# A change to a kernel

A Trainium2 kernel in raw Bass. Each change is traced through the code before it is run; then its result is given, and at the end why.

## The inputs

The reference program's inputs, by name, type and shape:

~~~text
x: float32 [128, 128, 128]
adj: float32 [128, 128, 128]
nodemask: float32 [128, 128]
L0_gnn_W1: float32 [5, 128, 256]
L0_gnn_b1: float32 [5, 256]
L0_gnn_W2: float32 [5, 256, 128]
L0_gnn_b2: float32 [5, 128]
L0_gnn_fusion_w: float32 [5]
L0_ffn_Wg: float32 [8, 128]
L0_ffn_bg: float32 [8]
L0_ffn_W1: float32 [8, 512, 128]
L0_ffn_b1: float32 [8, 512]
L0_ffn_W2: float32 [8, 128, 512]
L0_ffn_b2: float32 [8, 128]
L1_gnn_W: float32 [128, 128]
L1_gnn_b: float32 [128]
L1_ffn_sW1: float32 [128, 128]
L1_ffn_sb1: float32 [128]
L1_ffn_sW2: float32 [128, 128]
L1_ffn_sb2: float32 [128]
L1_ffn_sW3: float32 [128, 128]
L1_ffn_sb3: float32 [128]
L1_ffn_eW1: float32 [4, 128, 128]
L1_ffn_eb1: float32 [4, 128]
L1_ffn_eW2: float32 [4, 128, 64]
L1_ffn_eb2: float32 [4, 64]
L1_ffn_eW3: float32 [4, 64, 128]
L1_ffn_eb3: float32 [4, 128]
L1_ffn_gW: float32 [128, 4]
L1_ffn_gb: float32 [4]
~~~

## The kernel

This version passes the check below. Parts that the changes do not touch are left out, as marked.

~~~python
import numpy as np
import concourse.bass as bass
from concourse import mybir
from contextlib import ExitStack
F32 = mybir.dt.float32
F16 = mybir.dt.float16
F32R = mybir.dt.float32r
I32 = mybir.dt.int32
U16 = mybir.dt.uint16
ALU = mybir.AluOpType
ACT = mybir.ActivationFunctionType
AX = mybir.AxisListType
P = 128
B = 128
N = P
D = P
R = 4
W = R * P
GROUPS = [list(range(25)), [0, 1, 2, 3, 4, 5, 6, 7, 8], [0, 9, 10, 11, 12, 13, 14], [6, 7, 8, 12, 13, 14],
          [3, 4, 5, 9, 10, 11]]
GN = [len(g) for g in GROUPS]
GPT = [P // n for n in GN]
GB = [-(-(-(-B // k)) // R) for k in GPT]
GOFF = [sum(GN[:g]) for g in range(len(GROUPS))]
GR = sum(GN)
NGB = sum(GB)
GHID = 256
E0 = 8
H0 = 512
HC = H0 // P
TILE = 512
NT = (2 * B * N + E0 * (TILE - 1)) // TILE
NTP = NT + NT % 2
TB = 8
NCOL = NTP * R
WW = HC * P + HC * D
EW = WW + HC + 2
E1 = 4
KV = 97
GWID = GHID + 2 * D + 2 + D
BIG = -3.0e38
CODE = 1024
def consts():
    i = np.arange(P)
    ident = np.eye(P, dtype=np.float32)
    sel = np.zeros((GR, P), np.float32)
    for g, nodes in enumerate(GROUPS):
        for n, node in enumerate(nodes):
            sel[GOFF[g] + n, node] = 1
    before = (i[:, None] < i[None, :]).astype(np.float32)
    b8 = (np.arange(E0)[None, :] < np.arange(E0)[:, None]).astype(np.float32)
    cf = np.concatenate([
        ident,
        np.broadcast_to(np.arange(E0, 0, -1, dtype=np.float32), (P, E0)),
        np.broadcast_to(b8.reshape(1, -1), (P, E0 * E0)),
        np.broadcast_to(np.arange(P, dtype=np.float32), (P, P)),
        i[:, None].astype(np.float32),
        np.broadcast_to(np.arange(NTP, dtype=np.float32), (P, NTP)),
        (i[:, None] + P * i[None, :] + CODE).astype(np.uint16).view(np.float16).astype(np.float32),
    ], axis=1)
    ch = np.concatenate([
        before, np.ones((P, P), np.float32),
        np.broadcast_to(np.arange(P, dtype=np.float32), (P, P)),
        np.broadcast_to(np.arange(NCOL, dtype=np.float32), (P, NCOL)),
    ], axis=1).astype(np.float16)
    selp = np.zeros((2 * R * E1, R, 2, P), np.float32)
    for k in range(R):
        for e in range(E1):
            selp[k * E1 + e::R * E1, k, e // 2, (e % 2) * 64:(e % 2) * 64 + 64] = 1
    return cf, ch, sel, selp
CF_ID, CF_PRI, CF_B8, CF_T, CF_P, CF_J = 0, P, P + E0, P + E0 + E0 * E0, 2 * P + E0 + E0 * E0, 2 * P + E0 + E0 * E0 + 1
CF_C = CF_J + NTP
CF_W = CF_C + B
CH_U, CH_1, CH_I, CH_H = 0, P, 2 * P, 3 * P
CH_W = 3 * P + NCOL
def build(nc, x_tok, x_grp, a_grp, w_grp, fus, wg, bg, w_exp, a_t, w_gcn, b_gcn, mask_t,
          w_s, b_s, e_w1, e_w2, e_w3, b_e, b_out, gw, gb, cf_d, ch_d, sel_d, selp_d, out):
    xln_d = nc.dram_tensor("xln_scratch", (B * N, D), F32, kind="Internal").ap()
    y_d = nc.dram_tensor("expert_rows_scratch", (NTP * TILE, D), F32, kind="Internal").ap()
    c_d = [nc.dram_tensor(f"group_rows_scratch{g}", (GB[g] * R * GPT[g] * GN[g], D), F32, kind="Internal").ap()
           for g in range(len(GROUPS))]
    top = ExitStack()
    with top:
        def alloc(ctx, name, shape, dt=F32):
            return ctx.enter_context(nc.sbuf_tensor(name, shape, dt))
        def bank(ctx, name, shape, dt=F32):
            return ctx.enter_context(nc.psum_tensor(name, shape, dt))
        def sem(name):
            return top.enter_context(nc.semaphore(name))
# ... lines 90 to 122 left out
        xtok = alloc(top, "xtok", [P, B, D])
        cf = alloc(top, "cf", [P, CF_W])
        ch = alloc(top, "ch", [P, CH_W], F16)
        mhalf = alloc(top, "mhalf", [P, 2 * R])
        ident = cf[:, CF_ID:CF_ID + P]
        pos_i = alloc(top, "pos_i", [P, 2, B], I32)
        prob = alloc(top, "prob", [P, 2, B])
        dis = alloc(top, "dis", [P, B])
        ids = alloc(top, "ids", [P, NCOL], I32)
        texp = alloc(top, "texp", [P, NTP], I32)
        x_loaded = sem("x_loaded")
        half_set = sem("half_set")
        passed = sem("passed")
        with ExitStack() as ctx:
# ... lines 137 to 198 left out
            with nc.Block() as block:
                @block.sync
                def _(sp):
                    sp.dma_start(cf[:, :], cf_d).then_inc(c_loaded, 16)
                    sp.dma_start(ch[:, :], ch_d).then_inc(c_loaded, 16)
                    sp.dma_start(fw[:, :], fus).then_inc(c_loaded, 16)
                    def load(j):
                        sp.dma_start(xg[j % 2][:, :, :], x_grp[j]).then_inc(loaded[j % 2], 16)
                        sp.dma_start(ar[j % 2][:, :, :], a_grp[j]).then_inc(loaded[j % 2], 16)
                    def store(j):
                        g, b = batch_of[j]
                        rows = GPT[g] * GN[g]
                        dst = c_d[g][b * R * rows:(b + 1) * R * rows, :].rearrange("(k r) d -> r k d", r=rows)
                        sp.wait_ge(orl_ready, j + 1)
                        sp.dma_start(dst, orl[j % 2][0:rows, :, :]).then_inc(stored[j % 2], 16)
                    load(0)
                    load(1)
                    for j in range(NGB + 3):
                        if j >= 3:
                            store(j - 3)
                        if j < NGB:
                            if j >= 2:
                                sp.wait_ge(z_done, j - 1)
                            sp.dma_start(wj[j % 2][:, :], w_grp[j]).then_inc(w_loaded[j % 2], 16)
                        if j % 2 == 0 and j < NGB:
                            n = B * j // NGB, B * (j + 2) // NGB
                            sp.dma_start(xtok[:, n[0]:n[1], :], x_tok[:, n[0]:n[1], :]).then_inc(x_loaded, 16)
                        if j + 2 < NGB:
                            sp.wait_ge(xs_ready, j + 1)
                            sp.wait_ge(ah_ready, j + 1)
                            load(j + 2)
                    sp.wait_ge(stored[0], 16 * (NGB // 2) + 1)
                    sp.wait_ge(stored[1], 16 * (NGB // 2) + 1)
                    sp.wait_ge(x_loaded, 16 * (NGB // 2))
                @block.gpsimd
                def _(pool):
                    nc.gpsimd.memset(mhalf[:, :], -0.5).then_inc(half_set, 1)
                    pool.wait_ge(half_set, 1)
                    pool.wait_ge(c_loaded, 48)
                    plus = ident.unsqueeze(1).to_broadcast([P, R, P])
                    def body(i, p, first, middle, back):
                        j = i + p
                        if first:
                            pool.wait_ge(loaded[p], 16 * i + 32)
                            if middle:
                                pool.wait_ge(y_done, j)
                            nc.gpsimd.tensor_tensor(ag[p][:, :, :], ar[p][:, :, :], plus, ALU.add)\
                              .then_inc(ag_ready, 1)
                            pool.wait_ge(pre_ready, j + 1)
                            nc.gpsimd.tensor_tensor(root[p][:, :], pre[p][:, :], mhalf[:, :], ALU.pow)\
                              .then_inc(root_done, 1)
                            if back:
                                pool.wait_ge(o_done, j - 1)
                            nc.gpsimd.tensor_tensor(ah[p][:, :, :], ar[p][:, :, :], plus, ALU.add)\
                              .then_inc(ah_ready, 1)
                    turns3(pool, NGB, body)
                @block.scalar
                def _(act):
                    act.sem_inc(stored[0], 1)
                    act.sem_inc(stored[1], 1)
                    act.wait_ge(fus_s, 2)
                    nc.scalar.activation(fe[:, :], fe[:, :], ACT.Exp).then_inc(fus_exp, 1)
                    def body(i, p, first, middle, back):
                        j = i + p
                        q = 1 - p
                        if middle:
                            act.wait_ge(t_done, j)
                            nc.scalar.activation(yt[:, :], p_t[:, :, :].rearrange("p r d -> p (r d)"), ACT.Copy)\
                              .then_inc(yt_ready, 1)
                            for c in range(2):
                                act.wait_ge(h_done, 2 * j + c - 1)
                                nc.scalar.activation(ht[:, c, :], p_h[c][:, :], ACT.Relu,
                                                     bias=wj[q][:, GHID + 2 * D + c:GHID + 2 * D + c + 1])\
                                  .then_inc(ht_ready, 1)
                        if back:
                            act.wait_ge(os_ready, j)
                            act.wait_ge(stored[p], 8 * i - 15)
                            nc.scalar.activation(orl[p][:, :, :], os_[p][:, :, :], ACT.Relu).then_inc(orl_ready, 1)
                    turns3(act, NGB, body)
                @block.tensor
                def _(pe):
                    def body(i, p, first, middle, back):
                        j = i + p
                        q = 1 - p
                        if middle:
                            pe.wait_ge(xs_ready, j)
                            for k in range(R):
                                last = nc.tensor.matmul(p_y[:, k, :], ag[q][:, k, :], xs[q][:, k, :],
                                                        start=True, stop=True)
                            last.then_inc(y_done, 1)
                        if back:
                            pe.wait_ge(ht_ready, 2 * j - 2)
                            for k in range(R):
                                for c in range(2):
                                    last = nc.tensor.matmul(p_z[:, k, :], ht[:, c, k * P:(k + 1) * P],
                                                            wj[p][:, GHID + c * D:GHID + (c + 1) * D],
                                                            start=(c == 0), stop=(c == 1))
                            last.then_inc(z_done, 1)
                        if first:
                            pe.wait_ge(ag_ready, j + 1)
                            for k in range(R):
                                last = nc.tensor.matmul(p_deg[:, k:k + 1], ag[p][:, k, :], ones[:, :],
                                                        start=True, stop=True)
                            last.then_inc(deg_done, 1)
                        if middle:
                            pe.wait_ge(ys_ready, j)
                            for k in range(R):
                                last = nc.tensor.transpose(p_t[:, k, :], ys[:, k, :], ident)
                            last.then_inc(t_done, 1)
                        if back:
                            pe.wait_ge(zs_ready, j - 1)
                            pe.wait_ge(ah_ready, j - 1)
                            pe.wait_ge(os_ready, j - 1)
                            for k in range(R):
                                last = nc.tensor.matmul(p_o[:, k, :], ah[p][:, k, :], zs[:, k, :],
                                                        start=True, stop=True)
                            last.then_inc(o_done, 1)
                        if middle:
                            pe.wait_ge(w_loaded[q], 8 * i + 16 if p else 8 * i)
                            pe.wait_ge(yt_ready, j)
                            for c in range(2):
                                nc.tensor.matmul(p_h[c][:, :], wj[q][:, c * P:(c + 1) * P], yt[:, :],
                                                 start=True, stop=True).then_inc(h_done, 1)
                    pe.wait_ge(set_, 1)
                    pe.wait_ge(c_loaded, 48)
                    turns3(pe, NGB, body)
                @block.vector
                def _(dve):
# ... lines 327 to 338 left out
                    for g in range(len(GROUPS)):
                        a = sum(GB[:g])
                        last = nc.vector.tensor_copy(wb[:, a:a + GB[g]], fw[:, g:g + 1].to_broadcast([P, GB[g]]))
                    last.then_inc(fus_s, 1)
                    dve.wait_ge(fus_s, 6)
                    dve.sem_inc(os_ready, 1)
                    def body(i, p, first, middle, back):
                        j = i + p
# ... lines 347 to 352 left out
                        if middle:
                            dve.wait_ge(y_done, j)
                            nc.vector.tensor_tensor(ys[:, :, :], p_y[:, :, :],
                                                    dinv[q][:, :].unsqueeze(2).to_broadcast([P, R, D]), ALU.mult)\
                              .then_inc(ys_ready, 1)
                        if first:
                            dve.wait_ge(stat_s, j + 1)
                            dve.sem_inc(passed, 1)
                            for k in range(R):
                                last = nc.vector.bn_aggr(mv[p][:, k, :], st[p][:, k, :])
# ... lines 363 to 365 left out
                        if back:
                            dve.wait_ge(z_done, j - 1)
                            nc.vector.tensor_tensor(zs[:, :, :], p_z[:, :, :],
                                                    dinv[p][:, :].unsqueeze(2).to_broadcast([P, R, D]), ALU.mult)\
                              .then_inc(zs_ready, 1)
                        if first:
                            dve.wait_ge(deg_done, j + 1)
                            nc.vector.tensor_scalar(nz[p][:, :], p_deg[:, 0:R], 0.0, None, ALU.is_equal)\
                              .then_inc(pre_s, 1)
                            dve.wait_ge(pre_s, j + 1)
# ... lines 376 to 379 left out
                        if middle:
                            dve.wait_ge(w_loaded[q], 8 * i + 16 if p else 8 * i)
                            if back:
                                dve.wait_ge(os_ready, j - 1)
# ... lines 384 to 414 left out
        with ExitStack() as ctx:
            RG = 2 * R
            NB = B // RG
# ... lines 418 to 449 left out
            with nc.Block() as block:
                @block.sync
                def _(sp):
                    def load(j, p):
                        for g in range(len(GROUPS)):
                            src = c_d[g][0:B * GN[g], :].rearrange("(b n) d -> n b d", n=GN[g])
                            sp.dma_start(ct[p][GOFF[g]:GOFF[g] + GN[g], :, :], src[:, bass.ds(RG * j, RG), :])\
                              .then_inc(loaded[p], 16)
                    def load_rows(j, p):
                        sp.dma_start(an[p][:, :, :], a_t.rearrange("m b n -> b m n")[:, bass.ds(RG * j, RG), :])\
                          .then_inc(an_loaded[p], 16)
                    def store(j, p):
                        sp.wait_ge(xl_ready, 2 * j + 2)
                        sp.dma_start(xln_d.rearrange("(b n) d -> n b d", n=N)[:, bass.ds(RG * j, RG), :],
                                     xl[p][:, :, :]).then_inc(stored[p], 16)
                    load(0, 0)
                    sp.dma_start(sel[:, :], sel_d).then_inc(c_loaded, 16)
                    sp.dma_start(wgt[:, :], wg).then_inc(c_loaded, 16)
                    sp.dma_start(bgs[:, :], bg).then_inc(c_loaded, 16)
                    load(1, 1)
                    load_rows(0, 0)
                    load_rows(1, 1)
                    with sp.Fori(0, NB - 3, 2) as i:
                        for p in range(2):
                            sp.wait_ge(sel_done, i + p + 1)
                            load(i + p + 2, p)
                            sp.wait_ge(deg_ready, i + p + 1)
                            load_rows(i + p + 2, p)
                            store(i + p, p)
                    store(NB - 2, 0)
                    store(NB - 1, 1)
                    for p in range(2):
                        sp.wait_ge(stored[p], 8 * NB + 1)
                @block.gpsimd
                def _(pool):
                    def roots(j, p):
                        pool.wait_ge(pre_ready, j + 1)
                        nc.gpsimd.tensor_tensor(root[p][:, :], pre[p][:, :], mhalf[:, 0:RG], ALU.pow)\
                          .then_inc(root_done, 1)
                    roots(0, 0)
                    roots(1, 1)
                    with pool.Fori(2, NB - 1, 2) as i:
                        for p in range(2):
                            pool.wait_ge(xl_ready, 2 * (i + p) - 2)
                            roots(i + p, p)
                @block.scalar
                def _(act):
                    def body(i, p, first, second, third, last_):
                        j = i + p
                        if third:
                            act.wait_ge(stored[p], 8 * i - 15)
                            act.wait_ge(nb_ready, j - 1)
                            act.sem_inc(passed, 1)
                            for k in range(RG):
                                ins = nc.scalar.activation(
                                    xl[p][:, k, :],
                                    xtok[:, bass.ds(RG * (j - 2) + k, 1), :].rearrange("p a d -> p (a d)"),
                                    ACT.Identity, scale=root[p][:, k:k + 1], bias=nb[p][:, k:k + 1])
                                if k % R == R - 1:
                                    ins.then_inc(xl_ready, 1)
                            for h in range(2):
                                act.wait_ge(t_done, 2 * j - 3 + h)
                                nc.scalar.activation(xt[:, h, :], p_t[h][:, :, :].rearrange("p r d -> p (r d)"),
                                                     ACT.Copy).then_inc(xt_ready, 1)
                    turns4(act, NB, body)
                @block.tensor
                def _(pe):
                    def body(i, p, first, second, third, last_):
                        j = i + p
                        if first:
                            pe.wait_ge(loaded[p], 40 * i + 80)
                            if third:
                                pe.wait_ge(x1_ready, j - 1)
                            for h in range(2):
                                last = nc.tensor.matmul(
                                    p_sel[p][:, h * R:(h + 1) * R, :].rearrange("p r d -> p (r d)"), sel[:, :],
                                    ct[p][:, h * R:(h + 1) * R, :].rearrange("p r d -> p (r d)"),
                                    start=True, stop=True)
                            last.then_inc(sel_done, 1)
                        if last_:
                            pe.wait_ge(xt_ready, 2 * j - 4)
                            pe.wait_ge(lg_ready, j - 2)
                            for k in range(RG):
                                last = nc.tensor.matmul(p_lg[:, k * E0:(k + 1) * E0],
                                                        xt[:, k // R, (k % R) * P:(k % R + 1) * P], wgt[:, :],
                                                        start=True, stop=True)
                            last.then_inc(lg_done, 1)
                        if third:
                            for h in range(2):
                                pe.wait_ge(xl_ready, 2 * j - 3 + h)
                                for k in range(R):
                                    last = nc.tensor.transpose(p_t[h][:, k, :], xl[p][:, h * R + k, :], ident)
                                last.then_inc(t_done, 1)
                    pe.wait_ge(c_loaded, 48)
                    turns4(pe, NB, body)
                @block.vector
                def _(dve):
                    dve.sem_inc(stored[0], 1)
                    dve.sem_inc(stored[1], 1)
                    dve.sem_inc(lg_ready, 1)
                    dve.wait_ge(c_loaded, 48)
                    def body(i, p, first, second, third, last_):
                        j = i + p
                        q = 1 - p
                        b = j - 1
                        if third:
                            dve.wait_ge(root_done, j - 1)
                            nc.vector.scalar_tensor_tensor(nb[p][:, :], mv[p][:, :, 0], -1.0, root[p][:, :],
                                                           ALU.mult, ALU.mult).then_inc(nb_ready, 1)
                        if second:
                            rows = xtok[:, bass.ds(RG * b, RG), :]
                            dve.wait_ge(sel_done, j)
                            nc.vector.tensor_tensor(rows, rows, p_sel[q][:, :, :], ALU.add).then_inc(x1_ready, 1)
                            dve.wait_ge(x1_ready, j)
                            dve.sem_inc(passed, 1)
                            for k in range(RG):
                                last = nc.vector.bn_stats(st[:, k, :], xtok[:, bass.ds(RG * b + k, 1), :])
                            last.then_inc(stat_s, 1)
                            dve.wait_ge(stat_s, j)
                            dve.sem_inc(passed, 1)
                            for k in range(RG):
                                last = nc.vector.bn_aggr(mv[q][:, k, :], st[:, k, :])
                            last.then_inc(mv_s, 1)
                            dve.wait_ge(mv_s, j)
                            nc.vector.tensor_scalar(pre[q][:, :], mv[q][:, :, 1], 1e-5, None, ALU.add)\
                              .then_inc(pre_ready, 1)
                        if first:
                            dve.wait_ge(an_loaded[p], 8 * i + 16)
                            dve.sem_inc(passed, 1)
                            nc.vector.tensor_reduce(part[:, bass.ds(j, 1), :].rearrange("p a n -> p (a n)"),
                                                    an[p][:, :, :].rearrange("p m n -> p n m"), AX.X, ALU.add)\
                              .then_inc(deg_ready, 1)
                        if last_:
                            dve.wait_ge(lg_done, j - 2)
                            nc.vector.tensor_tensor(lg[:, bass.ds(RG * (j - 3), RG), :],
                                                    p_lg[:, 0:RG * E0].rearrange("p (b e) -> p b e", e=E0),
                                                    bgs[:, :].unsqueeze(1).to_broadcast([P, RG, E0]), ALU.add)\
                              .then_inc(lg_ready, 1)
                    turns4(dve, NB, body)
        with ExitStack() as ctx:
            wide = alloc(ctx, "wide", [P, B, E0])
            deg = alloc(ctx, "deg", [P, N])
            dis_g = alloc(ctx, "dis_g", [P, N])
            mask = [alloc(ctx, f"mask{k}", [P, B, E0]) for k in range(2)]
            top_s = [alloc(ctx, f"top_s{k}", [P, B]) for k in range(2)]
            pm = alloc(ctx, "pm", [P, B])
            dif = alloc(ctx, "dif", [P, B])
            mb = alloc(ctx, "mb", [P, B, E0], F16)
            tot = alloc(ctx, "tot", [P, E0], F16)
            tu = alloc(ctx, "tu", [P, E0, B], F16)
            cnt_i = alloc(ctx, "cnt_i", [P, E0], I32)
            ntl = alloc(ctx, "ntl", [P, E0])
            b8 = alloc(ctx, "b8", [P, E0, E0])
            base = alloc(ctx, "base", [P, E0])
            end = alloc(ctx, "end", [P, E0])
            base_r = alloc(ctx, "base_r", [P, E0])
            posf = alloc(ctx, "posf", [P, E0, B])
            pos_f = alloc(ctx, "pos_f", [P, 2, B])
            lo_i = alloc(ctx, "lo_i", [P, 2, B], I32)
            hi_i = alloc(ctx, "hi_i", [P, 2, B], I32)
            tge = alloc(ctx, "tge", [P, NTP, E0])
            tex = alloc(ctx, "tex", [P, NTP])
            lo_h = alloc(ctx, "lo_h", [P, 2, B], F16)
            iota_l = alloc(ctx, "iota_l", [P, P, TB], F16)
            hi_f = alloc(ctx, "hi_f", [P, 2, B])
            lc = [alloc(ctx, f"lc{p}", [P, 2, P, TB], F16) for p in range(2)]
            hh = [alloc(ctx, f"hh{p}", [P, TB, 2, NCOL], F16) for p in range(2)]
            idh = alloc(ctx, "idh", [P, NCOL], F16)
            p_rank = bank(ctx, "p_rank", [P, E0, B])
            p_tot = bank(ctx, "p_tot", [P, 512])
            p_cnt = bank(ctx, "p_cnt", [P, 512])
            p_id = bank(ctx, "p_id", [P, 512])
            p_dis = bank(ctx, "p_dis", [P, 512])
            s = sem("s_steps")
            dif_ready = sem("s_dif_ready")
            exp_done = sem("s_exp_done")
            mb_ready = sem("s_mb_ready")
            tot_done = sem("s_tot_done")
            tot_ready = sem("s_tot_ready")
            tu_ready = sem("s_tu_ready")
            cnt_done = sem("s_cnt_done")
            rank_done = sem("s_rank_done")
            hot_ready = sem("s_hot_ready")
            hot_used = sem("s_hot_used")
            dis_turned = sem("s_dis_turned")
            deg_safe = sem("s_deg_safe")
            dis_done = sem("s_dis_done")
            with nc.Block() as block:
                @block.gpsimd
                def _(pool):
                    pool.wait_ge(deg_safe, 1)
                    nc.gpsimd.tensor_tensor(dis_g[:, :], deg[:, :], mhalf[:, 0:1].to_broadcast([P, N]), ALU.pow)\
                      .then_inc(dis_done, 1)
                    pool.wait_ge(dis_done, 1)
                @block.sync
                def _(sp):
                    sp.dma_start(wall[:, :, :], w_exp).then_inc(w_loaded, 16)
                    sp.wait_ge(w_loaded, 16)
                @block.scalar
                def _(act):
                    act.wait_ge(dif_ready, 1)
                    nc.scalar.activation(dif[:, :], dif[:, :], ACT.Exp).then_inc(exp_done, 1)
                @block.tensor
                def _(pe):
                    ones16 = ch[:, CH_1:CH_1 + P]
                    pe.wait_ge(mb_ready, 1)
                    for e in range(E0):
                        last = nc.tensor.matmul(p_tot[:, e:e + 1], mb[:, :, e], ones16[:, 0:1], start=True, stop=True)
                    last.then_inc(tot_done, 1)
                    pe.wait_ge(tot_ready, 1)
                    nc.tensor.matmul(p_cnt[:, 0:E0], ones16, tot[:, :], start=True, stop=True).then_inc(cnt_done, 1)
                    pe.wait_ge(tu_ready, 1)
                    for h in range(2):
                        e = slice(h * E0 // 2, (h + 1) * E0 // 2)
                        nc.tensor.matmul(p_rank[:, e, :], ch[:, CH_U:CH_U + P],
                                         mb[:, :, e].rearrange("p b e -> p e b"), start=True, stop=False)
                        nc.tensor.matmul(p_rank[:, e, :], ones16, tu[:, e, :], start=False, stop=True)\
                          .then_inc(rank_done, 1)
                    for m in range(B // TB):
                        pe.wait_ge(hot_ready, m + 1)
                        for t in range(TB):
                            for k in range(2):
                                last = nc.tensor.matmul(p_id[:, 0:NCOL], lc[m % 2][:, k, :, t], hh[m % 2][:, t, k, :],
                                                        start=(m == 0 and t == 0 and k == 0),
                                                        stop=(m == B // TB - 1 and t == TB - 1 and k == 1))
                        last.then_inc(hot_used, 1)
                    pe.wait_ge(dis_done, 1)
                    nc.tensor.transpose(p_dis[:, 0:N], dis_g[:, :], ident).then_inc(dis_turned, 1)
                @block.vector
                def _(dve):
                    count = [0]
                    def step(ins):
                        count[0] += 1
                        ins.then_inc(s, 1)
                        dve.wait_ge(s, count[0])
                    pri = cf[:, CF_PRI:CF_PRI + E0].unsqueeze(1).to_broadcast([P, B, E0])
                    flat = lambda t: t[:, :, :].rearrange("p b e -> p (b e)")
                    step(nc.vector.tensor_reduce(deg[:, :], part[:, :, :].rearrange("p j n -> p n j"), AX.X, ALU.add))
                    nc.vector.tensor_scalar(deg[:, :], deg[:, :], 1.0, 1e-8, ALU.add, ALU.add).then_inc(deg_safe, 1)
                    src = lg
                    for k in range(2):
                        step(nc.vector.tensor_reduce(top_s[k][:, :], src[:, :, :], AX.X, ALU.max))
                        step(nc.vector.tensor_tensor(wide[:, :, :], src[:, :, :],
                                                     top_s[k][:, :].unsqueeze(2).to_broadcast([P, B, E0]),
                                                     ALU.is_equal))
                        step(nc.vector.tensor_tensor(wide[:, :, :], wide[:, :, :], pri, ALU.mult))
                        step(nc.vector.tensor_reduce(pm[:, :], wide[:, :, :], AX.X, ALU.max))
                        step(nc.vector.tensor_tensor(mask[k][:, :, :], wide[:, :, :],
                                                     pm[:, :].unsqueeze(2).to_broadcast([P, B, E0]), ALU.is_equal))
                        if k == 0:
                            step(nc.vector.scalar_tensor_tensor(flat(lg), flat(mask[0]), BIG, flat(lg),
                                                                ALU.mult, ALU.add))
                    nc.vector.tensor_tensor(mb[:, :, :], mask[0][:, :, :], mask[1][:, :, :], ALU.add)\
                      .then_inc(mb_ready, 1)
                    nc.vector.tensor_tensor(dif[:, :], top_s[1][:, :], top_s[0][:, :], ALU.subtract)\
                      .then_inc(dif_ready, 1)
                    step(nc.vector.tensor_copy(iota_l[:, :, :],
                                               ch[:, CH_I:CH_I + P].unsqueeze(2).to_broadcast([P, P, TB])))
                    dve.wait_ge(tot_done, 1)
                    nc.vector.tensor_copy(tot[:, :], p_tot[:, 0:E0]).then_inc(tot_ready, 1)
                    nc.vector.tensor_tensor(tu[:, :, :], p_tot[:, 0:E0].unsqueeze(2).to_broadcast([P, E0, B]),
                                            ch[:, CH_U:CH_U + P].unsqueeze(1).to_broadcast([P, E0, B]), ALU.mult)\
                      .then_inc(tu_ready, 1)
                    dve.wait_ge(cnt_done, 1)
                    step(nc.vector.tensor_scalar(cnt_i[:, :], p_cnt[:, 0:E0], float(TILE - 1), None, ALU.add))
                    step(nc.vector.tensor_single_scalar(cnt_i[:, :], cnt_i[:, :], TILE.bit_length() - 1,
                                                        ALU.logical_shift_right))
                    step(nc.vector.tensor_copy(ntl[:, :], cnt_i[:, :]))
                    step(nc.vector.tensor_tensor(b8[:, :, :], ntl[:, :].unsqueeze(1).to_broadcast([P, E0, E0]),
                                                 cf[:, CF_B8:CF_B8 + E0 * E0].rearrange("p (a b) -> p a b", b=E0),
                                                 ALU.mult))
                    step(nc.vector.tensor_reduce(base[:, :], b8[:, :, :], AX.X, ALU.add))
                    nc.vector.tensor_tensor(end[:, :], base[:, :], ntl[:, :], ALU.add)
                    step(nc.vector.tensor_scalar(base_r[:, :], base[:, :], float(TILE), None, ALU.mult))
                    step(nc.vector.tensor_tensor(tge[:, :, :],
                                                 cf[:, CF_J:CF_J + NTP].unsqueeze(2).to_broadcast([P, NTP, E0]),
                                                 end[:, :].unsqueeze(1).to_broadcast([P, NTP, E0]), ALU.is_ge))
                    step(nc.vector.tensor_reduce(tex[:, :], tge[:, :, :], AX.X, ALU.add))
                    step(nc.vector.tensor_scalar(texp[:, :], tex[:, :], float(E0 - 1), None, ALU.min))
                    for hb in range(2):
                        dve.wait_ge(rank_done, hb + 1)
                        e = slice(hb * E0 // 2, (hb + 1) * E0 // 2)
                        step(nc.vector.tensor_tensor(posf[:, e, :], p_rank[:, e, :],
                                                     base_r[:, e].unsqueeze(2).to_broadcast([P, E0 // 2, B]), ALU.add))
                    for k in range(2):
                        step(nc.vector.tensor_tensor(wide[:, :, :], mask[k][:, :, :],
                                                     posf[:, :, :].rearrange("p e b -> p b e"), ALU.mult))
                        step(nc.vector.tensor_reduce(pos_f[:, k, :], wide[:, :, :], AX.X, ALU.add))
                    step(nc.vector.tensor_copy(pos_i[:, :, :], pos_f[:, :, :]))
                    nc.vector.tensor_single_scalar(lo_i[:, :, :], pos_i[:, :, :], P - 1, ALU.bitwise_and)
                    step(nc.vector.tensor_single_scalar(hi_i[:, :, :], pos_i[:, :, :], P.bit_length() - 1,
                                                        ALU.logical_shift_right))
                    nc.vector.tensor_copy(lo_h[:, :, :], lo_i[:, :, :])
                    step(nc.vector.tensor_copy(hi_f[:, :, :], hi_i[:, :, :]))
                    dve.wait_ge(exp_done, 1)
                    step(nc.vector.tensor_scalar(pm[:, :], dif[:, :], 1.0, None, ALU.add))
                    step(nc.vector.reciprocal(prob[:, 0, :], pm[:, :]))
                    step(nc.vector.tensor_tensor(prob[:, 1, :], dif[:, :], prob[:, 0, :], ALU.mult))
                    iota_c = ch[:, CH_H:CH_H + NCOL]
                    for m in range(B // TB):
                        if m >= 2:
                            dve.wait_ge(hot_used, m - 1)
                        for k in range(2):
                            nc.vector.tensor_tensor(lc[m % 2][:, k, :, :], iota_l[:, :, :],
                                                    lo_h[:, k, TB * m:TB * m + TB].unsqueeze(1)
                                                    .to_broadcast([P, P, TB]), ALU.is_equal)
                        for t in range(TB):
                            b = TB * m + t
                            for k in range(2):
                                last = nc.vector.tensor_scalar(hh[m % 2][:, t, k, :], iota_c, hi_f[:, k, b:b + 1],
                                                               cf[:, CF_C + b:CF_C + b + 1], ALU.is_equal, ALU.mult)
                        last.then_inc(hot_ready, 1)
                    dve.wait_ge(dis_turned, 1)
                    nc.vector.tensor_copy(dis[:, :], p_dis[:, 0:N])
                    dve.wait_ge(hot_used, B // TB)
                    step(nc.vector.tensor_copy(idh[:, :], p_id[:, 0:NCOL]))
                    step(nc.vector.tensor_scalar(ids[:, :], idh[:, :].bitcast(U16), float(-CODE), 0.0,
                                                 ALU.add, ALU.max))
        lgp.close()
        wgcn = alloc(top, "wgcn", [P, D])
        bgcn = alloc(top, "bgcn", [P, D])
        maskt = alloc(top, "maskt", [P, B])
        ws = alloc(top, "ws", [P, 3 * P])
        bs = alloc(top, "bs", [P, 2])
        w1 = alloc(top, "w1", [P, E1, P])
        w2 = alloc(top, "w2", [P, E1, P // 2])
        w3 = alloc(top, "w3", [P, 2, D])
        be = alloc(top, "be", [P, E1 + 2])
        vraw = alloc(top, "vraw", [KV, R, D])
        gws = alloc(top, "gws", [P, E1])
        gbs = alloc(top, "gbs", [P, E1])
        selraw = alloc(top, "selraw", [2 * R * E1, R, 2, P])
        c_loaded = sem("l_consts_loaded")
        NC = 13
        with ExitStack() as ctx:
            wh = [alloc(ctx, f"wh{p}", [P, WW], F32R) for p in range(2)]
            wl = [alloc(ctx, f"wl{p}", [P, WW], F32R) for p in range(2)]
            bc = [alloc(ctx, f"bc{p}", [P, EW - WW]) for p in range(2)]
            xg = [alloc(ctx, f"exg{p}", [P, R, D]) for p in range(2)]
            xh = [alloc(ctx, f"exh{p}", [P, W], F32R) for p in range(2)]
            xl = [alloc(ctx, f"exl{p}", [P, W], F32R) for p in range(2)]
            hr = [alloc(ctx, f"ehr{k}", [P, W]) for k in range(2)]
            hh = alloc(ctx, "ehh", [P, HC, W], F32R)
            hl = alloc(ctx, "ehl", [P, HC, W], F32R)
            yt = [alloc(ctx, f"eyt{p}", [P, W]) for p in range(2)]
            yo = [alloc(ctx, f"eyo{p}", [P, R, D]) for p in range(2)]
            idx = [alloc(ctx, f"eidx{p}", [P, R], I32) for p in range(2)]
            p_x = bank(ctx, "p_ex", [P, R, D])
            p_h = [bank(ctx, f"p_eh{c}", [P, W]) for c in range(HC)]
            p_y = [bank(ctx, f"p_ey{p}", [P, W]) for p in range(2)]
            p_yo = bank(ctx, "p_eyo", [P, R, D])
            cols1 = lambda c: slice(c * P, (c + 1) * P)
# ... lines 802 to 819 left out
            with nc.Block() as block:
                @block.sync
                def _(sp):
                    for dst, src in ((wgcn[:, :], w_gcn), (bgcn[:, :], b_gcn), (maskt[:, :], mask_t),
                                     (ws[:, :], w_s), (bs[:, :], b_s), (w1[:, :, :], e_w1), (w2[:, :, :], e_w2),
                                     (w3[:, :, :], e_w3), (be[:, :], b_e), (vraw[:, :, :], b_out),
                                     (gws[:, :], gw), (gbs[:, :], gb), (selraw[:, :, :, :], selp_d)):
                        sp.dma_start(dst, src).then_inc(c_loaded, 16)
                    dst = y_d.rearrange("(t p) d -> p t d", p=P)
                    with sp.Fori(0, NTP - 1, 2) as i:
                        for p in range(2):
                            sp.wait_ge(yo_ready, i + p + 1)
                            sp.dma_start(dst[:, bass.ds((i + p) * R, R), :], yo[p][:, :, :]).then_inc(stored[p], 16)
                    for p in range(2):
                        sp.wait_ge(stored[p], 8 * NTP + 1)
                    sp.wait_ge(c_loaded, 16 * NC)
                @block.gpsimd
                def _(pool):
                    def gather(j, p):
                        nc.gpsimd.tensor_copy(idx[p][:, :], ids[:, bass.ds(j * R, R)]).then_inc(idx_ready, 1)
                        pool.wait_ge(idx_ready, j + 1)
                        pool.sem_inc(passed, 1)
                        for k in range(R):
                            pool.indirect_dma_start(
                                out=xg[p][:, k, :], out_offset=None, in_=xln_d,
                                in_offset=bass.IndirectOffsetOnAxis(ap=idx[p][:, k:k + 1], axis=0))\
                                .then_inc(gathered[p], 16)
                    gather(0, 0)
                    gather(1, 1)
                    with pool.Fori(2, NTP - 1, 2) as i:
                        for p in range(2):
                            pool.wait_ge(x_done, i + p - 1)
                            gather(i + p, p)
                @block.scalar
                def _(act):
                    def evacuate(j, p):
                        act.wait_ge(x_done, j + 1)
                        nc.scalar.activation(xh[p][:, :], p_x[:, :, :].rearrange("p r d -> p (r d)"), ACT.Copy)\
                          .then_inc(xh_ready, 1)
                    def hidden(j, p, c):
                        act.wait_ge(h_done, HC * j + c + 1)
                        act.wait_ge(hl_ready, HC * j + c + 1)
                        nc.scalar.activation(hr[c % 2][:, :], p_h[c][:, :], ACT.Relu, bias=bc[p][:, c:c + 1])\
                          .then_inc(hr_ready, 1)
                        act.wait_ge(hr_ready, HC * j + c + 1)
                        nc.scalar.activation(hh[:, c, :], hr[c % 2][:, :], ACT.Copy).then_inc(hh_ready, 1)
                    def turned(j, i, p):
                        act.wait_ge(yo_done, j + 1)
                        act.wait_ge(stored[p], 8 * i + 1)
                        nc.scalar.activation(yo[p][:, :, :], p_yo[:, :, :], ACT.Copy).then_inc(yo_ready, 1)
                    def turn(i, p, after, before):
                        j = i + p
                        hidden(j, p, 0)
                        hidden(j, p, 1)
                        if after:
                            evacuate(j + 1, 1 - p)
                        hidden(j, p, 2)
                        if before:
                            turned(j - 1, i if p else i - 2, 1 - p)
                        hidden(j, p, 3)
                    evacuate(0, 0)
                    turn(0, 0, True, False)
                    turn(0, 1, True, True)
                    with act.Fori(2, NTP - 3, 2) as i:
                        turn(i, 0, True, True)
                        turn(i, 1, True, True)
                    turn(NTP - 2, 0, True, True)
                    turn(NTP - 2, 1, False, True)
                    turned(NTP - 1, NTP - 2, 1)
                @block.tensor
                def _(pe):
# ... lines 891 to 902 left out
                    def down(j, p, c):
                        pe.wait_ge(hl_ready, HC * j + c + 3)
                        last = parts(p_y[p][:, :], wh[p][:, cols2(c)], wl[p][:, cols2(c)], hh[:, c, :], hl[:, c, :],
                                     c == 0, c == HC - 1)
                        if c == HC - 1:
# ... lines 908 to 915 left out
                    def turn(i, p, after, before):
# ... lines 917 to 926 left out
                        if after:
                            if isinstance(i, int):
                                transpose_x(j + 1, q, (j + 1) // 2)
                            else:
                                pe.wait_ge(gathered[q], (i + 2 * p) * (8 * R) + 16 * R)
                                for k in range(R):
# ... lines 933 to 953 left out
                def _(dve):
                    dve.sem_inc(stored[0], 1)
                    dve.sem_inc(stored[1], 1)
                    dve.sem_inc(hl_ready, 2)
                    def take(j, p, w, half, ready):
                        cols = slice(half * H0, (half + 1) * H0)
# ... lines 960 to 973 left out
                    def h_lo(j, c):
                        dve.wait_ge(hh_ready, HC * j + c + 1)
                        nc.vector.tensor_tensor(hl[:, c, :], hr[c % 2][:, :], hh[:, c, :].bitcast(F32), ALU.subtract)\
                          .then_inc(hl_ready, 1)
                    def rows(j, p):
# ... lines 979 to 1012 left out
        with ExitStack() as ctx:
            NB = B // R
# ... lines 1015 to 1086 left out
            SX = 17
            with nc.Block() as block:
                @block.sync
                def _(sp):
                    def load(j, p):
                        sp.dma_start(at[p][:, :, :], a_t[:, bass.ds(R * j, R), :]).then_inc(a_loaded[p], 16)
                    def body(i, p, complete, norm, aggregate, hidden, finish):
                        j = i + p
                        if complete and aggregate:
                            sp.wait_ge(ag_done, j - 1)
                        if complete:
                            load(j, p)
                        if finish:
                            sp.wait_ge(out_ready, j - 2)
                            sp.dma_start(out.rearrange("b n d -> n b d")[:, bass.ds(R * (j - 4), R), :],
                                         outx[p][:, :, :]).then_inc(stored[p], 16)
                    turns5(sp, NB, body)
                    for p in range(2):
                        sp.wait_ge(stored[p], 8 * NB + 1)
                @block.gpsimd
                def _(pool):
                    def rows(j, p, c):
                        for k in range(R):
                            pool.indirect_dma_start(
                                out=yg[p][:, c, k, :], out_offset=None, in_=y_d,
                                in_offset=bass.IndirectOffsetOnAxis(ap=idx[p][:, c, k:k + 1], axis=0))\
                                .then_inc(gathered[p], 16)
                    def roots(n, k):
                        pool.wait_ge(pre_ready[k], n)
                        nc.gpsimd.tensor_tensor(root[k][:, :], pre[k][:, :], mhalf[:, 0:R], ALU.pow)\
                          .then_inc(root_done[k], 1)
                    def body(i, p, complete, norm, aggregate, hidden, finish):
                        j = i + p
                        q = 1 - p
                        more = complete and not (isinstance(j, int) and j == NB - 1)
                        if more:
                            pool.wait_ge(idx_ready, j + 2)
                            if norm:
                                pool.wait_ge(x2_ready, 2 * j)
                            pool.sem_inc(passed, 1)
                            rows(j + 1, q, 0)
                        if complete:
                            roots(j + 1, 0)
                        if aggregate:
                            roots(j - 1, 1)
                        if more:
                            rows(j + 1, q, 1)
                    pool.wait_ge(idx_ready, 1)
                    rows(0, 0, 0)
                    rows(0, 0, 1)
                    turns5(pool, NB, body)
                @block.scalar
                def _(act):
                    act.sem_inc(stored[0], 1)
                    act.sem_inc(stored[1], 1)
                    act.wait_ge(set_, 2)
                    def relu(c, u, dst, bias):
                        act.wait_ge(h_done, 8 * c + u + 1)
                        nc.scalar.activation(dst, p_h[u % 2][:, :], ACT.Relu, bias=bias).then_inc(h_ready, 1)
                    def normalise(b, k, scale):
                        act.wait_ge(nb_ready[k], b + 1)
                        act.sem_inc(passed, 1)
# ... lines 1149 to 1153 left out
                    def body(i, p, complete, norm, aggregate, hidden, finish):
                        j = i + p
                        c = j - 3
                        if hidden:
                            act.wait_ge(t4_done, j - 2)
                            nc.scalar.activation(x4t[:, :], flat(p_tb), ACT.Copy).then_inc(x4t_ready, 1)
                        if aggregate:
                            act.wait_ge(ag_done, j - 1)
                            nc.scalar.activation(agt[:, :], flat(p_ta), ACT.Copy).then_inc(agt_ready, 1)
                            act.wait_ge(hl_done, j - 1)
                            act.sem_inc(passed, 1)
# ... lines 1165 to 1280 left out
                def _(dve):
# ... lines 1282 to 1314 left out
                    def body(i, p, complete, norm, aggregate, hidden, finish):
# ... lines 1316 to 1347 left out
                        if norm:
                            dve.wait_ge(root_done[0], j)
                            dve.wait_ge(xn_ready[0], j - 1) if aggregate else None
                            nc.vector.tensor_tensor(rd[:, :], root[0][:, :], dis[:, bass.ds(R * (j - 1), R)], ALU.mult)\
                              .then_inc(rd_s, 1)
# ... lines 1353 to 1375 left out
                        if norm:
                            dve.wait_ge(a_loaded[q], 8 * i + 16 if p else 8 * i)
                            nc.vector.tensor_tensor(at[q][:, :, :], at[q][:, :, :],
                                                    ident.unsqueeze(1).to_broadcast([P, R, P]), ALU.add)\
# ... lines 1380 to 1532 left out
        np.zeros((P, E0, 1), f)], axis=2)
# ... lines 1534 to 1538 left out
    cf, ch, sel, selp = consts()
# ... lines 1540 to 1551 left out
def kernel(**inputs):
# ... lines 1553 to 1556 left out
    for name, a in layout(**{k: np.asarray(v) for k, v in inputs.items()}).items():
        arrays["in_" + name] = np.ascontiguousarray(a)
        args.append(nc.dram_tensor("in_" + name, a.shape, mybir.dt.from_np(a.dtype), kind="ExternalInput").ap())
    out = nc.dram_tensor("out_0", (B, N, D), F32, kind="ExternalOutput").ap()
# ... lines 1561 to 1564 left out
~~~

## The check

Each version is built for the chip and then run in the instruction-level simulator with its race detector on. The run must end, and the outputs must be finite and agree with the reference within bounds. A version can fail by a data race, a semaphore race, a deadlock, NaN or inf, wrong values, a read of memory that it has not written, or a refusal by the build. The simulator fills memory that was never written with NaN and refuses most reads of bytes that still belong to an earlier tile.

## Change 1, to the kernel above

~~~diff
--- before.py
+++ after.py
@@ -32,6 +32,8 @@
 NT = (2 * B * N + E0 * (TILE - 1)) // TILE
 NTP = NT + NT % 2
 TB = 8
+TA = 2
+PM = 4
 NCOL = NTP * R
 WW = HC * P + HC * D
 EW = WW + HC + 2
@@ -615,6 +617,9 @@
             lc = [alloc(ctx, f"lc{p}", [P, 2, P, TB], F16) for p in range(2)]
             hh = [alloc(ctx, f"hh{p}", [P, TB, 2, NCOL], F16) for p in range(2)]
             idh = alloc(ctx, "idh", [P, NCOL], F16)
+            gap = [alloc(ctx, f"gap{k}", [P, NCOL], F16) for k in range(2)]
+            neg_hi = alloc(ctx, "neg_hi", [P, 2, B])
+            neg_c = alloc(ctx, "neg_c", [P, B])
             p_rank = bank(ctx, "p_rank", [P, E0, B])
             p_tot = bank(ctx, "p_tot", [P, 512])
             p_cnt = bank(ctx, "p_cnt", [P, 512])
@@ -631,6 +636,11 @@
             rank_done = sem("s_rank_done")
             hot_ready = sem("s_hot_ready")
             hot_used = sem("s_hot_used")
+            hi_ready = sem("s_hi_ready")
+            neg_ready = sem("s_neg_ready")
+            gap_ready = sem("s_gap_ready")
+            act_hot = sem("s_act_hot")
+            pool_hot = sem("s_pool_hot")
             dis_turned = sem("s_dis_turned")
             deg_safe = sem("s_deg_safe")
             dis_done = sem("s_dis_done")
@@ -641,6 +651,12 @@
                     nc.gpsimd.tensor_tensor(dis_g[:, :], deg[:, :], mhalf[:, 0:1].to_broadcast([P, N]), ALU.pow)\
                       .then_inc(dis_done, 1)
                     pool.wait_ge(dis_done, 1)
+                    pool.wait_ge(hi_ready, 1)
+                    for m in range(PM, B // TB):
+                        pool.wait_ge(hot_used, m - 1)
+                        nc.gpsimd.tensor_tensor(lc[m % 2][:, 1, :, :], iota_l[:, :, :],
+                                                lo_h[:, 1, TB * m:TB * m + TB].unsqueeze(1)
+                                                .to_broadcast([P, P, TB]), ALU.is_equal).then_inc(pool_hot, 1)
                 @block.sync
                 def _(sp):
                     sp.dma_start(wall[:, :, :], w_exp).then_inc(w_loaded, 16)
@@ -649,6 +665,26 @@
                 def _(act):
                     act.wait_ge(dif_ready, 1)
                     nc.scalar.activation(dif[:, :], dif[:, :], ACT.Exp).then_inc(exp_done, 1)
+                    nc.scalar.activation(neg_c[:, :], cf[:, CF_C:CF_C + B], ACT.Copy, scale=-1.0)
+                    act.wait_ge(hi_ready, 1)
+                    nc.scalar.activation(neg_hi[:, :, :], hi_f[:, :, :], ACT.Copy, scale=-1.0).then_inc(neg_ready, 1)
+                    act.wait_ge(neg_ready, 1)
+                    made = 0
+                    for m in range(B // TB):
+                        if m >= 2:
+                            act.wait_ge(hot_used, m - 1)
+                        for t in range(TB - TA, TB):
+                            b = TB * m + t
+                            for k in range(2):
+                                nc.scalar.activation(gap[k][:, :], ch[:, CH_H:CH_H + NCOL], ACT.Abs,
+                                                     bias=neg_hi[:, k, b:b + 1]).then_inc(gap_ready, 1)
+                            for k in range(2):
+                                made += 1
+                                act.wait_ge(gap_ready, made)
+                                last = nc.scalar.activation(hh[m % 2][:, t, k, :], gap[k][:, :], ACT.Relu,
+                                                            scale=neg_c[:, b:b + 1],
+                                                            bias=cf[:, CF_C + b:CF_C + b + 1])
+                        last.then_inc(act_hot, 1)
                 @block.tensor
                 def _(pe):
                     ones16 = ch[:, CH_1:CH_1 + P]
@@ -667,6 +703,9 @@
                           .then_inc(rank_done, 1)
                     for m in range(B // TB):
                         pe.wait_ge(hot_ready, m + 1)
+                        pe.wait_ge(act_hot, m + 1)
+                        if m >= PM:
+                            pe.wait_ge(pool_hot, m - PM + 1)
                         for t in range(TB):
                             for k in range(2):
                                 last = nc.tensor.matmul(p_id[:, 0:NCOL], lc[m % 2][:, k, :, t], hh[m % 2][:, t, k, :],
@@ -741,6 +780,7 @@
                                                         ALU.logical_shift_right))
                     nc.vector.tensor_copy(lo_h[:, :, :], lo_i[:, :, :])
                     step(nc.vector.tensor_copy(hi_f[:, :, :], hi_i[:, :, :]))
+                    dve.sem_inc(hi_ready, 1)
                     dve.wait_ge(exp_done, 1)
                     step(nc.vector.tensor_scalar(pm[:, :], dif[:, :], 1.0, None, ALU.add))
                     step(nc.vector.reciprocal(prob[:, 0, :], pm[:, :]))
@@ -749,11 +789,11 @@
                     for m in range(B // TB):
                         if m >= 2:
                             dve.wait_ge(hot_used, m - 1)
-                        for k in range(2):
+                        for k in range(2 if m < PM else 1):
                             nc.vector.tensor_tensor(lc[m % 2][:, k, :, :], iota_l[:, :, :],
                                                     lo_h[:, k, TB * m:TB * m + TB].unsqueeze(1)
                                                     .to_broadcast([P, P, TB]), ALU.is_equal)
-                        for t in range(TB):
+                        for t in range(TB - TA):
                             b = TB * m + t
                             for k in range(2):
                                 last = nc.vector.tensor_scalar(hh[m % 2][:, t, k, :], iota_c, hi_f[:, k, b:b + 1],
~~~

### Trace

1. Hunks in order.
   - Constants TA=2 and PM=4.
   - SBUF buffers gap[0..1] [P,288] fp16, neg_hi [P,2,128] and neg_c [P,128] fp32.
   - Semaphores hi_ready, neg_ready, gap_ready, act_hot, pool_hot.
   - Pool builds lc[m%2][:,1] for m=4..15.
   - ACT builds neg_c, neg_hi, and hh[m%2][:,6..7] for every m through gap.
   - PE adds waits on act_hot and, from m=4, on pool_hot.
   - DVE increments hi_ready, builds lc[:,1] only for m<4, and builds hh only for t=0..5.

2. Constants. NT=(32768+4088)//512=71, so NTP=72 and NCOL=288. B//TB=16 trips. No existing shape changes.

3. Space. The new buffers take 2·576+1024+512=2688 bytes per partition. The printed buffers live in this stage sum to about 133 KiB, counting xtok at 65536. The stage-local part is near 60 KB, with hh at 18432 and lc at 8192. The hidden wall, lg and part, if sized as their uses suggest, add about 45 KB. The sum is near 181 KB of roughly 208 KiB, which leaves far more than 5 KiB. No PSUM bank is added.

4. Coverage of hh. DVE runs `for t in range(TB - TA)`, so t=0..5. ACT runs `range(TB - TA, TB)`, so t=6,7. PE reads t=0..7 and both k. Every slice is written on each trip, by one engine only.

5. Coverage of lc. At m=0..3 DVE writes k=0,1. At m=4..15 DVE writes k=0 and Pool writes k=1. PE waits `pool_hot, m - PM + 1`: 1 at m=4, 7 at m=10, 12 at m=15. Pool increments exactly 12 times, so the last wait is met and no early one is short.

6. Does Pool overwrite lc while PE reads it? At m=4 Pool waits hot_used≥3, which the matmuls of m=2 signal, the last readers of slot 0. At m=15 it waits 14, signalled by m=13, the last reader of slot 1. DVE's own k=1 writes at m=2,3 precede those matmuls through hot_ready, so write-after-write is ordered transitively.

7. Pool inputs. iota_l is written inside `step`, and the wait follows. lo_h is copied without an increment, but the next DVE instruction is `step(... hi_f ...)`, and its completion is awaited before `dve.sem_inc(hi_ready, 1)`. The Trainium skill gives VectorE's queue as strict FIFO, so the later completion covers the lo_h copy. The increment sits after a real completion wait, not merely after issue. Pool touches only SBUF, and each core reads and writes its own partitions. The operands [P,128,8] match after the broadcast.

8. ACT startup. Exp on dif is issued first and increments exp_done, so DVE's `wait_ge(exp_done, 1)` does not depend on the new work. The read of cf has no local wait, but cf was loaded and awaited in earlier blocks. neg_c carries no increment. Is it complete before its first use as a scale operand? neg_hi follows it on the same FIFO engine and increments neg_ready, and `act.wait_ge(neg_ready, 1)` precedes the loop. The skill's warning that a [P,1] scalar produced on the same engine is read stale without a semaphore is met by that wait, for both buffers.

9. gap_ready counts. First t: Abs k=0 gives 1 and Abs k=1 gives 2. Relu k=0 waits 1 and Relu k=1 waits 2. Second t: Abs gives 3,4 and the waits are 3,4. Each trip adds 4, so m=7 uses 29..32 and m=15 uses 61..64. Only ACT increments it, in order. Read-after-write on gap is closed for each k.

10. Write-after-read on gap: may the next t's Abs into gap[0] overtake the Relu that read it? No semaphore covers that Relu's completion; the last wait covers only Abs k=1. Between them stands Relu k=1, and the destination is streamed element by element behind its own input. ACT is strict FIFO, and the reader's elements enter the pipe before the next instruction's do. The hazards that the skill describes without a wait are reads of a result not yet landed, and this is the reverse. This is the thinnest ordering in the change, resting on engine order rather than a semaphore. Write-after-write on gap[0] is covered by the earlier gap_ready wait.

11. hh slots on ACT. For m≥2 `act.wait_ge(hot_used, m - 1)` comes first: m=2 waits 1, m=15 waits 14. Both name the completed matmuls that last read that slot. act_hot is incremented once per m on the last Relu, and PE waits m+1. FIFO completion covers the other three Relus.

12. Deadlock. At m=0 and 1 ACT and DVE need nothing from PE. PE m needs ACT, DVE and, from 4, Pool at m. Those need PE only at m-2. Pool first needs deg_safe, dis_done and hi_ready, none of which depends on the loop. PE's prior waits (mb, tot, tu) depend on DVE alone. DVE reaches hi_ready after rank_done, which PE issues before its loop. No cycle appears.

13. hot_used now has three waiting engines but one incrementer, and nothing clears it. hot_ready stays on the last DVE tensor_scalar at t=5, k=1, after DVE's own lc writes.

14. Values. gap=|column−hi| is an integer no larger than 288 for valid positions, exact in fp16. Relu(−c·gap+c): gap=0 gives c; gap=1 gives exactly 0; gap≥2 is negative and gives 0. c is the fp32 value of a normal fp16 pattern, from 0x0400 (code 1024) up to 0x43FF (17407), so it is finite, positive and unchanged by the fp16 write. That equals DVE's is_equal·c. A fused or split multiply-add gives the same zero, because the product with 1 is exact. Relu, Abs and Copy are cheap functions that the skill places in every table set, and its precision table gives relu and abs a budget of 1 ULP, so the multi-ULP spline errors do not enter.

15. Operand legality. Abs takes a [P,1] fp32 bias. Relu takes [P,1] fp32 scale and bias, a form the skill allows. Copy takes an immediate scale of −1.0. fp16 outputs go to SBUF only. Pool `is_equal` is an elementwise compare on fp16; the Trainium skill does not say it is barred.

16. Block end. PE's last waits on act_hot=16 and pool_hot=12 consume all new producer work, and DVE waits hot_used≥16 before reading p_id. The dis path is untouched: `dis_done` is reached before Pool's new loop.

17. Weighing. No failure follows from the printed lines. The riskiest new access is the rewrite of gap[k] after the preceding Relu, closed by ACT's in-order stream. Next is neg_c without an increment, closed by `act.wait_ge(neg_ready, 1)`. The forecast is a pass, with remaining doubt over the detector's view of the gap rewrite and over Pool's compare.

Verdict before the run: it passes the check (chance of passing: 82 in 100).

### Result

The version was refused by the build.

~~~text
AssertionError: tensor_tensor on nc.gpsimd: is_equal with in0 dt.float16, in1 dt.float16 and out dt.float16 has no Pool-engine datapath: with a floating-point out the Pool engine runs only pow, or add, subtract and mult on floating-point inputs (neuron-cc: NCC_IBIR766 "the Pool engine only supports pow/add/subtract/mult for float TensorTensor", or NCC_IXCG966 / NCC_IXCG083 when in0 is a 32- or 64-bit integer); use nc.vector.tensor_tensor
  line 1601, in kernel: build(nc, *args, out)
  line 648, in build: @block.gpsimd
  line 657, in _: nc.gpsimd.tensor_tensor(lc[m % 2][:, 1, :, :], iota_l[:, :, :],
~~~

## Trying a fix

The message refuses the Pool instruction at line 657, the new write of `lc[m % 2][:, 1, :, :]`: `ALU.is_equal` on float16 inputs with a float16 output. With a floating-point output, Pool's `tensor_tensor` runs only pow, add, subtract and mult. Step 15 took the compare for an ordinary elementwise operation. This is the only Pool compare the change adds; the other printed Pool `tensor_tensor` calls use add or pow.

A repair that leaves Pool a share of `lc` has to supply the same 1 or 0 through allowed operations. Pool can form d = iota - lo, then d * d, in place. ACT can finish with Relu(1 - d * d). The bias 1.0 is the last of the priorities 8..1, column `CF_PRI + E0 - 1`. Moving the compare back to DVE would undo that share. Pool's two instructions need a wait between them, ACT must wait for the second, and PE must wait for ACT's result.

~~~diff
--- before.py
+++ after.py
@@ -657,5 +657,9 @@
                         nc.gpsimd.tensor_tensor(lc[m % 2][:, 1, :, :], iota_l[:, :, :],
                                                 lo_h[:, 1, TB * m:TB * m + TB].unsqueeze(1)
-                                                .to_broadcast([P, P, TB]), ALU.is_equal).then_inc(pool_hot, 1)
+                                                .to_broadcast([P, P, TB]), ALU.subtract).then_inc(pool_hot, 1)
+                        pool.wait_ge(pool_hot, 2 * (m - PM) + 1)
+                        nc.gpsimd.tensor_tensor(lc[m % 2][:, 1, :, :], lc[m % 2][:, 1, :, :],
+                                                lc[m % 2][:, 1, :, :], ALU.mult).then_inc(pool_hot, 1)
+                        pool.wait_ge(pool_hot, 2 * (m - PM) + 2)
                 @block.sync
                 def _(sp):
@@ -685,4 +689,8 @@
                                                             scale=neg_c[:, b:b + 1],
                                                             bias=cf[:, CF_C + b:CF_C + b + 1])
+                        if m >= PM:
+                            act.wait_ge(pool_hot, 2 * (m - PM) + 2)
+                            last = nc.scalar.activation(lc[m % 2][:, 1, :, :], lc[m % 2][:, 1, :, :], ACT.Relu,
+                                                        scale=-1.0, bias=cf[:, CF_PRI + E0 - 1:CF_PRI + E0])
                         last.then_inc(act_hot, 1)
                 @block.tensor
@@ -706,5 +714,5 @@
                         pe.wait_ge(act_hot, m + 1)
                         if m >= PM:
-                            pe.wait_ge(pool_hot, m - PM + 1)
+                            pe.wait_ge(pool_hot, 2 * (m - PM) + 2)
                         for t in range(TB):
                             for k in range(2):
~~~

Only subtract and mult remain on Pool. d * d is at most 16129, finite in float16; 0 and 1 are exact, so Relu gives 1 only at equality. `pool_hot` now reaches 24, and `act_hot` still reaches 16, now signalled by the `lc` Relu from m = 4. No space is added, and trip m still needs PE only at m - 2. The refusal may have hidden a race on the `gap` rewrite or on the unmarked ACT writes, which is the main doubt. Chance of passing: 77 in 100.

The patched version failed with a data race.

~~~text
RaceCondition: Single-core race (core 0)
WRITE(gap0) without proper synchronization with prior op READ(gap0) which is Activation instruction #231, but this WRITE is only synchronized with Activation instructions through #230.
Prior Instruction I-1758 : ACT Activation wait:S[s_gap_ready]>=1 out=[dt.float16@hh0_set+3456:[[4608, 128], [1, 288]]] in=[dt.float16@gap0_set:[[288, 128], [1, 288]], dt.float32@cf_set+407:[[529, 128], [1, 1]], dt.float32@neg_c_set+6:[[128, 128], [1, 1]], 0] func=ActivationFunctionType.Relu 
Current Instruction I-1761 : ACT Activation out=[dt.float16@gap0_set:[[288, 128], [1, 288]]] in=[dt.float16@ch_set+384:[[672, 128], [1, 288]], dt.float32@neg_hi_set+7:[[256, 128], [1, 1]], 1, 0] func=ActivationFunctionType.Abs  update:S[s_gap_ready]++1
~~~

### A second try, on top of the first

The first fault is gone: the build accepts Pool's subtract and mult, and the run reaches a race that the refusal hid. READ(gap0) is the Relu I-1758, Activation instruction #231: bias column 407 is `CF_C` + 6, so b = 6, k = 0. The WRITE is the Abs I-1761 for b = 7. Between them ACT waits only for `gap_ready` >= 2, the Abs k = 1, which is #230. Nothing waits for a Relu, and step 10's engine order does not satisfy the detector. `gap[1]` has the same slip, as do later trips, since PE's signal reached by `hot_used` is older than the preceding trip's Relus. In this try each Relu signals too, and ACT waits for both before the next Abs. `gap_ready` can carry it; more buffers would only delay reuse. The last Relu then cannot keep `act_hot` as its one increment, so a `sem_inc` after the wait replaces it for m < PM.

~~~diff
--- before.py
+++ after.py
@@ -683,15 +683,19 @@
                                 nc.scalar.activation(gap[k][:, :], ch[:, CH_H:CH_H + NCOL], ACT.Abs,
                                                      bias=neg_hi[:, k, b:b + 1]).then_inc(gap_ready, 1)
+                            made += 2
+                            act.wait_ge(gap_ready, made)
                             for k in range(2):
-                                made += 1
-                                act.wait_ge(gap_ready, made)
-                                last = nc.scalar.activation(hh[m % 2][:, t, k, :], gap[k][:, :], ACT.Relu,
-                                                            scale=neg_c[:, b:b + 1],
-                                                            bias=cf[:, CF_C + b:CF_C + b + 1])
+                                nc.scalar.activation(hh[m % 2][:, t, k, :], gap[k][:, :], ACT.Relu,
+                                                     scale=neg_c[:, b:b + 1],
+                                                     bias=cf[:, CF_C + b:CF_C + b + 1]).then_inc(gap_ready, 1)
+                            made += 2
+                            act.wait_ge(gap_ready, made)
                         if m >= PM:
                             act.wait_ge(pool_hot, 2 * (m - PM) + 2)
                             last = nc.scalar.activation(lc[m % 2][:, 1, :, :], lc[m % 2][:, 1, :, :], ACT.Relu,
                                                         scale=-1.0, bias=cf[:, CF_PRI + E0 - 1:CF_PRI + E0])
-                        last.then_inc(act_hot, 1)
+                            last.then_inc(act_hot, 1)
+                        else:
+                            act.sem_inc(act_hot, 1)
                 @block.tensor
                 def _(pe):
~~~

Each t adds four increments to `gap_ready`: two Abs, awaited before the Relus, then two Relus, awaited before the next Abs. Every wait takes the full count, so no increment stands in for another, and the total is 128. `act_hot` still rises once per trip, after the `hh` writes have landed. The waits name only ACT's own earlier work, so no cycle arises. The remaining doubt is the later Pool and ACT sharing of `lc`, which this run had not reached. Chance of passing: 85 in 100.

The patched version passed the check.

The passing run confirms that the build accepts Pool's subtract and mult, and that the `gap` waits and Pool and ACT's sharing of `lc` satisfy the detector; the patched version was not run on a chip. The patch cures both faults for the check. It gives up Pool's direct compare, adds an ACT pass over `lc`, and makes the Relu of k = 0 wait for the Abs of k = 1, whose result it does not read. Separate waits per k would order less. "Nothing waits for a Relu" is false: PE waited on `last.then_inc(act_hot, 1)`. What lacked was ACT's wait before the next Abs. "More buffers would only delay reuse" is too strong: by the printed waits, eight `gap` buffers would put each reuse two trips later, behind a `hot_used` wait that already follows PE's wait on `act_hot`.

## Why change 1 failed

The deciding rule comes from the message: with a floating-point out, Pool's `tensor_tensor` runs only `pow`, or `add`, `subtract` and `mult` on floating-point inputs. Semaphore values and loop order play no part in the refusal. Before the change the compare stood on `nc.vector`, whose datapath the rule does not restrict.

The second fault has its own rule: an ACT write over a buffer that an earlier ACT instruction reads needs a wait covering that reader's completion, or an explicit drain. The detector does not take queue order for it. The kernel before the change had no `gap` to rewrite.

On a chip. The build refuses this version, so no program exists and nothing reaches a chip.

The trace in hindsight. Step 15 failed: it passed "Pool `is_equal`" as "an elementwise compare on fp16" and took it as allowed because it knew of no bar. The printed code showed the instruction to be of a new kind: the Pool `tensor_tensor` calls printed before the change were all `ALU.add` or `ALU.pow`, while every `ALU.is_equal` stood on `nc.vector`. Step 7 checked the ordering, memory, partitions and shapes of Pool's operands but not the op with its dtypes, and step 17 kept Pool's compare as mere residual doubt.

Step 10 failed too. It saw that no semaphore covers the Relu that reads `gap[0]`, yet claimed that in-order ACT closes the rewrite. The Trainium skill's page on ScalarE says that back-to-back ACTIVATEs overlap, so strict FIFO alone does not establish that closure. Step 17 repeated the claim when it called the rewrite "closed by ACT's in-order stream". The first try's run reported this rewrite as a data race, and the patched version passed once ACT waited for both Relus. The runs do not show whether a chip would have gone wrong there.

To carry over. When a `tensor_tensor` moves from `nc.vector` to `nc.gpsimd`, check the ALU op together with the input and output dtypes against what Pool supports. A floating-point output leaves only `pow`, or `add`, `subtract` and `mult` on floating-point inputs. When an engine rewrites a buffer that its own earlier instruction reads, look for a wait that covers that reader's completion, or an explicit drain.
